# A change to a kernel

A Trainium2 kernel in raw Bass. Each change is traced through the code before it is run; then its result is given, and at the end why.

## The inputs

The reference program's inputs, by name, type and shape:

~~~text
x: float32 [3125, 128]
src: int32 [100000]
dst: int32 [100000]
edge_type_8: int32 [100000]
L0_gnn_W1: float32 [128, 128]
L0_gnn_b1: float32 [128]
L0_gnn_g1: float32 [128]
L0_gnn_beta1: float32 [128]
L0_gnn_W2: float32 [128, 128]
L0_gnn_b2: float32 [128]
L0_gnn_g2: float32 [128]
L0_gnn_beta2: float32 [128]
L0_gnn_W3: float32 [128, 128]
L0_gnn_b3: float32 [128]
L0_gnn_g3: float32 [128]
L0_gnn_beta3: float32 [128]
L1_gnn_W: float32 [128, 128]
L1_gnn_b: float32 [128]
L2_gnn_eps: float32 [1]
L2_gnn_W1: float32 [128, 128]
L2_gnn_b1: float32 [128]
L2_gnn_g1: float32 [128]
L2_gnn_beta1: float32 [128]
L2_gnn_W2: float32 [128, 128]
L2_gnn_b2: float32 [128]
L2_gnn_g2: float32 [128]
L2_gnn_beta2: float32 [128]
L3_gnn_W1: float32 [8, 128, 256]
L3_gnn_root1: float32 [128, 256]
L3_gnn_b1: float32 [256]
L3_gnn_W2: float32 [8, 256, 128]
L3_gnn_root2: float32 [256, 128]
L3_gnn_b2: float32 [128]
~~~

## The kernel

This version passes the check below. Parts that the changes do not touch are left out, as marked.

~~~python
from contextlib import ExitStack
import concourse.bass as bass
from concourse import mybir
ALU = mybir.AluOpType
ACT = mybir.ActivationFunctionType
AX = mybir.AxisListType
F32 = mybir.dt.float32
F16 = mybir.dt.float16
I32 = mybir.dt.int32
U32 = mybir.dt.uint32
P = 128
EPS = 1e-5
REL = 8
WA, WA_LOG2 = 16, 4
WR, WR_LOG2 = 64, 6
REGS = 32
POOL_SHARE = (2, 5)
WORDS = 8
FIELDS = 8
AHEAD = 4
LEAD = 8
FX = 1024.0
ROWS_FIRST = 8
EARLY = 3
class Mark:
    def __init__(self, sem):
        self.sem, self.n = sem, 0
    def up(self, by=1):
        self.n += by
        return self.n
def turn_table(nb, solo):
    pieces, freed, at = [], [("act", 0)] * 6, {"act": 0, "dve": 0}
    for i in range(nb):
        for j0, n in [(i, 1)] + [(j, min(8, nb - j)) for j in range(i + 1, nb, 8)]:
            k = len(pieces)
            pa, pb = 2 * k % 6, (2 * k + 1) % 6
            p = dict(i=i, j0=j0, n=n, pa=pa, pb=pb, free_a=freed[pa], free_b=freed[pb])
# ... lines 38 to 48 left out
def gnn_stack(nc, io, out):
    N, D = io["x"].shape
    E = io["src"].shape[0]
    NB = -(-N // P)
    NP = NB * P
    FULL = N // P
    TAILN = N - FULL * P
    T = -(-E // P)
    TB = -(-T // P)
    TFULL = (E // P) // P
    TROWS = E // P - TFULL * P
    TREST = E - (E // P) * P
    TLAST = T - TFULL * P
    NWA = -(-N // WA)
    JA = T + NWA - 1
    JR = T + -(-N // WR) - 1
    H = io["L3_gnn_W1"].shape[2]
    HB = H // P
    CH = 512
    NCH = -(-NP // CH)
    chunk = [(c * CH, min(CH, NP - c * CH)) for c in range(NCH)]
    quads = [range(b, min(b + 4, NB)) for b in range(0, NB, 4)]
    NQ = len(quads)
    G = WR * REL // P
    GN = P // REL
    NW4 = NB * P // WR
    WPB = P // WR
    RR = REL + 1
    GB = WPB * G
    ctx = ExitStack()
    with ctx:
        def sem(name):
            return ctx.enter_context(nc.semaphore(name))
        def sb(name, shape, dt, where=None):
            return (where or ctx).enter_context(nc.sbuf_tensor(name, shape, dt))
        banks = ctx.enter_context(nc.psum_tensor("banks", [P, 8, CH], F32))
# ... lines 85 to 102 left out
        scr_w = nc.dram_tensor("scr_windows", [1, JR], I32, kind="Internal").ap()
        scr_t = nc.dram_tensor("scr_tiles", [1, JR], I32, kind="Internal").ap()
        scr_l = nc.dram_tensor("scr_last", [T], I32, kind="Internal").ap()
        scr_i = nc.dram_tensor("scr_index", [P, 2, T], I32, kind="Internal").ap()
        scr_c = nc.dram_tensor("scr_code", [P, JR], F32, kind="Internal").ap()
        table1 = nc.dram_tensor("table1", [NP, 2 * D], F16, kind="Internal").ap()
        table2 = nc.dram_tensor("table2", [NP * REL, 2 * D], F16, kind="Internal").ap()
        ROW_NAMES = ["L0_gnn_b1", "L0_gnn_g1", "L0_gnn_beta1", "L0_gnn_b2", "L0_gnn_g2", "L0_gnn_beta2",
                     "L0_gnn_b3", "L0_gnn_g3", "L0_gnn_beta3", "L1_gnn_b", "L3_gnn_b2"]
        ROW = {name: rows[:, k, :] for k, name in enumerate(ROW_NAMES)}
        COL_NAMES = ["L2_gnn_b1", "L2_gnn_g1", "L2_gnn_beta1", "L2_gnn_b2", "L2_gnn_g2", "L2_gnn_beta2"]
        COL = {name: colp[:, k:k + 1] for k, name in enumerate(COL_NAMES)}
        adj_ctx = ExitStack()
        adj = sb("adj", [P, NB, NP], F16, adj_ctx)
        flat = adj[:, :, :].rearrange("p b n -> p (b n)").bitcast(F32)
        carved = [0]
        def carve(shape, dt=F32):
# ... lines 120 to 127 left out
            if dt != F32:
                v = v.bitcast(dt)
            if len(shape) == 3:
                v = v.rearrange("p (a b) -> p a b", b=shape[2])
            if len(shape) == 4:
                v = v.rearrange("p (a b c) -> p a b c", b=shape[2], c=shape[3])
            assert carved[0] <= NB * NP // 2
# ... lines 135 to 137 left out
        NWORD = -(-JA // FIELDS)
        NGATE = -(-JA // 4)
# ... lines 140 to 152 left out
        S_LO, S_HI, TYPE, D_LO, D_HI, TILE = 0, 1, 2, (3, 5), (4, 6), 7
        piece = carve([P, 8, TB, P // 2], F16)
        NPICK = 5
# ... lines 156 to 169 left out
        LG = 4
        NLO, NHI, NWIN = 8, 8, 8
        AHEAD_LO, AHEAD_HI = 5, 6
        NC = NB * WA
        NG_LO = -(-JA // LG)
# ... lines 175 to 180 left out
        dense = ExitStack()
        split = sb("split", [P, NB, 2, D], F16, dense)
        hT = split[:, :, :, :].rearrange("p b s d -> p (b s d)").bitcast(F32)
        weights = sb("weights", [P, 7, D], F32, dense)
        deg = sb("deg", [P, NB], F32, dense)
        dinv = sb("dinv", [P, NB], F32, dense)
        W_NAMES = ["L0_gnn_W1", "L0_gnn_W2", "L0_gnn_W3", "L1_gnn_W", "L2_gnn_W1", "L2_gnn_W2"]
        WT = {name: weights[:, k, :] for k, name in enumerate(W_NAMES)}
# ... lines 189 to 191 left out
        NG, NSTG, NHOT = 16, 6, 6
        NPAIR = 3
# ... lines 194 to 227 left out
        PRODUCTS = ((1, 0), (0, 1), (0, 0))
        W2C = REL * D
        assert W2C == 2 * CH
        x_in, param_in, prev_in, plan_out, weight_in = (
            sem(n) for n in ("x_in", "param_in", "prev_in", "plan_out", "weight_in"))
        tab_in = [sem(f"tab_in{i}") for i in range(3)]
        list_in, l3_in, table1_out, final_out = (sem(n) for n in ("list_in", "l3_in", "table1_out", "final_out"))
        table2_out = [sem(f"table2_out{i}") for i in range(2)]
        gathered = [sem(f"gathered{i}") for i in range(NG)]
        PARAMS = 16 * (len(ROW_NAMES) + len(COL_NAMES) + HB + 1)
# ... lines 238 to 273 left out
        PICKS = [(0, a0, min(CH, JA - a0)) for a0 in range(0, JA, CH)]
        NADJ = len(PICKS)
        PICKS += [(1, a0, min(CH, JR - a0)) for a0 in range(0, JR, CH)]
        NREL = len(PICKS) - NADJ
        SUMS_OF = ({0: [S_LO], 1: [S_HI], 2: [D_LO[0], D_HI[0]], 3: [TILE]},
                   {1: [TYPE], 2: [D_LO[1], D_HI[1]], 3: [TILE]})
        def by_pool(g):
            return g * POOL_SHARE[0] % POOL_SHARE[1] < POOL_SHARE[0]
        def steps_of(g):
            return range(g * LG, min((g + 1) * LG, JA))
        pool_groups = [g for g in range(NG_LO) if by_pool(g)]
        low_at, made = {}, {True: 0, False: 0}
        for g in range(NG_LO):
            made[by_pool(g)] += len(steps_of(g))
            low_at[g] = made[by_pool(g)]
        TURNS = [turn_table(NB, 0), turn_table(NB, 18)]
        AGG = {"L0_1": 0, "L0_2": 1, "L0_3": 2, "L1": 3, "L2": 4}
        def flip(v, n):
            return v[:, 0:n * P].rearrange("p (n q) -> p n q", q=P)
        def bcast(row, n):
            return row.unsqueeze(1).broadcast_to([P, n, D])
        def percol(col):
            return col.unsqueeze(2).broadcast_to([P, col.shape[1], D])
        SQUARES = []
        SQUARES.append(("W1", bank[6], [sq1[:, c:c + H] for c in range(0, RR * H, H)]))
        SQUARES.append(("B1", bank[7], [sqb]))
        for q in range(2):
            SQUARES.append((f"w2{q}", bank[7 - q],
                            [sq2[:, h * W2C + q * CH:h * W2C + (q + 1) * CH] for h in range(HB)]))
        SQUARES.append(("R2", bank[7], [sqr]))
        NB_ODD, NB_EVEN = NB // 2, NB - NB // 2
        FRONT = 4
        def final_by_act(b):
            return b < 4 * FRONT or (b - 4 * FRONT) % (7 - FRONT) == 0
        def slots_of(w):
            mine = ((0,), (1, 3), (1, 3)) if w % 2 == 0 else ((0, 1), (3,), (0, 1, 3))
            return mine + (w + 1 + (w + 1) // 2, 2 * (w + 1) - (w + 1) // 2)
        def final_place(b):
            k, n, first = (b, FRONT, 0) if b < 4 * FRONT else (b - 4 * FRONT, 7 - FRONT, FRONT)
            at = k // n * P
            return (b - n if k >= n else None), bank[first + k % n][:, at:at + D]
        LATE = 4 * EARLY
        LATE_ODD = NB_ODD - LATE // 2
        NORM_ACT_LAST = 2 * LATE_ODD + NB_ODD + LATE_ODD + NB_ODD
        NORM_DVE_LAST = 2 * (NB - LATE_ODD) + NB + NB_EVEN + (NB - LATE_ODD) + NB_EVEN
        assert NCH == NQ
        block = ctx.enter_context(nc.Block())
        @block.sync
        def _(e):
            for i, name in enumerate(["src", "dst", "edge_type_8"]):
                e1 = io[name]
                n0 = TFULL * P * P
                e.dma_start(tab_i[:, i, 0:TFULL, :], e1[0:n0].rearrange("(b q e) -> q b e", q=P, e=P)).then_inc(tab_in[i], 16)
                if i == 0:
                    e.wait_ge(cleared, 3)
                e.dma_start(tab_i[0:TROWS, i, TFULL, :],
                            e1[n0:n0 + TROWS * P].rearrange("(q e) -> q e", e=P)).then_inc(tab_in[i], 16)
                e.dma_start(tab_i[TROWS:TROWS + 1, i, TFULL, 0:TREST],
                            e1[n0 + TROWS * P:E].rearrange("(q e) -> q e", q=1)).then_inc(tab_in[i], 16)
            e.dma_start(xres[:, 0:FULL, :], io["x"][0:FULL * P, :].rearrange("(b p) d -> p b d", p=P)).then_inc(x_in, 16)
            e.dma_start(xres[0:TAILN, FULL, :], io["x"][FULL * P:N, :]).then_inc(x_in, 16)
            e.wait_ge(index_set, 3)
            e.dma_start(scr_i, out_i[:, :, :]).then_inc(last_out, 16)
            e.dma_start(scr_l[0:TFULL * P].rearrange("(b q) -> q b", q=P), last_i[:, 0:TFULL],
                        allow_slow_non_contiguous=True).then_inc(last_out, 16)
            e.dma_start(scr_l[TFULL * P:T].rearrange("(q b) -> q b", b=1), last_i[0:TLAST, TFULL:TFULL + 1],
                        allow_slow_non_contiguous=True).then_inc(last_out, 16)
            for c in range(NREL):
                _, a0, n = PICKS[NADJ + c]
                e.wait_ge(rows_set, c + 1)
                e.dma_start(scr_c[:, a0:a0 + n], out_c[:, 0:n]).then_inc(plan_out, 16)
                e.dma_start(scr_w[:, a0:a0 + n], rows_i[:, 0, 0:n]).then_inc(plan_out, 16)
                e.dma_start(scr_t[:, a0:a0 + n], rows_i[:, 1, 0:n]).then_inc(plan_out, 16)
            gate_regs = [e.alloc_register(f"gate{i}") for i in range(REGS)]
            least = e.alloc_register("least_free")
            e.wait_ge(gates_set, 1)
            for g in range(NGATE):
                if g % REGS == 0:
                    n = min(REGS, NGATE - g)
                    e.load(gate_regs[0:n], gate_row[:, g:g + n])
                e.reg_alu(least, gate_regs[g % REGS], 1, ALU.max)
                e.wait_ge(window_free, least)
                e.sem_inc(gate, 1)
            e.wait_ge(selfed, 1)
            for k, name in enumerate(W_NAMES):
                e.dma_start(weights[:, k, :], io[name]).then_inc(weight_in, 16)
            e.wait_ge(summed, NCH * 5)
            e.wait_ge(plan_out, 48 * NREL)
            e.wait_ge(last_out, 48)
            e.dma_start(index[:, :, :], scr_i).then_inc(list_in, 16)
            e.dma_start(code_r[:, :], scr_c).then_inc(list_in, 16)
            e.dma_start(win, scr_w).then_inc(list_in, 16)
            e.dma_start(tile_row, scr_t).then_inc(list_in, 16)
            e.dma_start(last_row, scr_l.rearrange("(a t) -> a t", a=1)).then_inc(list_in, 16)
            e.dma_start(w1_r[:, 0:REL, :], io["L3_gnn_W1"].rearrange("r k o -> k r o")).then_inc(l3_in, 16)
            e.dma_start(w1_r[:, REL, :], io["L3_gnn_root1"]).then_inc(l3_in, 16)
            for h in range(HB):
                e.dma_start(w2_r[:, h, 0:REL, :],
                            io["L3_gnn_W2"][:, h * P:h * P + P, :].rearrange("r k o -> k r o")).then_inc(l3_in, 16)
            e.dma_start(w2_r[:, :, REL, :], io["L3_gnn_root2"].rearrange("(h k) o -> k h o", k=P)).then_inc(l3_in, 16)
            for i, quad in enumerate(quads):
                q0, q1 = quad[0], quad[-1] + 1
                e.wait_ge(split_lo, NQ * 5 + i + 1)
                e.dma_start(table1[q0 * P:q1 * P, :].rearrange("(b p) f -> p b f", p=P),
                            split[:, q0:q1, :, :].rearrange("p b q d -> p b (q d)")).then_inc(table1_out, 16)
            last_regs = [e.alloc_register(f"last_use{i}") for i in range(REGS)]
            def relay(which):
                for t in range(T):
                    u = t + LEAD - NG
                    if u >= 0 and t + LEAD < T:
                        if u % REGS == 0:
                            n = min(REGS, T - NG - u)
                            e.load(last_regs[0:n], last_row[:, u:u + n])
                        e.reg_alu(least, last_regs[u % REGS], 1, ALU.max)
                        e.wait_ge(staged_edges[which], least)
                        e.sem_inc(slot_free[which], 1)
                    e.wait_ge(gathered[t % NG], 16 * (which * (-(-(T - t % NG) // NG)) + t // NG + 1))
                    e.sem_inc(landed[which], 1)
            e.wait_ge(list_in, 80)
            relay(0)
            for nb in range(NB):
                s = nb % 2
                e.wait_ge(tab_low, 2 * nb + 2)
                e.dma_start(table2[nb * P * REL:(nb + 1) * P * REL, :].rearrange("(p r) f -> p (r f)", r=REL),
                            parts[:, s, :, :].rearrange("p r d -> p (r d)")).then_inc(table2_out[s], 16)
            relay(1)
            n_dve, n_act = 0, 0
            for i, quad in enumerate(quads):
                q0, q1 = quad[0], quad[-1] + 1
                n_act += sum(final_by_act(b) for b in quad)
                n_dve += sum(not final_by_act(b) for b in quad)
                e.wait_ge(norm_dve, NORM_DVE_LAST + n_dve)
                e.wait_ge(norm_act, NORM_ACT_LAST + n_act)
                if i < NQ - 1:
                    e.dma_start(out[q0 * P:q1 * P, :].rearrange("(b p) d -> p b d", p=P),
                                xres[:, q0:q1, :]).then_inc(final_out, 16)
                else:
                    if q0 < FULL:
                        e.dma_start(out[q0 * P:FULL * P, :].rearrange("(b p) d -> p b d", p=P),
                                    xres[:, q0:FULL, :]).then_inc(final_out, 16)
                    e.dma_start(out[FULL * P:N, :], xres[0:TAILN, FULL, :]).then_inc(final_out, 16)
            e.wait_ge(final_out, 16 * (NQ + (quads[-1][0] < FULL)))
        @block.tensor
        def _(e):
            e.wait_ge(ident8_set, 1)
            e.wait_ge(pieces_set, 1)
            for b in range(TB):
                rws = P if b < TFULL else TLAST
                at = slice(b % 4 * P, b % 4 * P + rws)
                for q in (S_LO, S_HI):
                    e.matmul(bank[4 + b // 4][:, at], piece[0:rws, q, b, :], ident16[0:rws, 0:rws],
# ... lines 425 to 470 left out
            def turn(t):
                pieces, freed = TURNS[t], {"act": back_act[t], "dve": back_dve[t]}
                def count(b):
                    last = [p for p in pieces if p["i"] == b][-1]["row_done"]
                    e.wait_ge(back_act[t], last["act"])
                    if last["dve"]:
                        e.wait_ge(back_dve[t], last["dve"])
                    for h in range(NB):
                        m = e.matmul(bank[7][:, b:b + 1], adj[:, h, b * P:b * P + P], ones16[:, :],
                                     start=(h == 0), stop=(h == NB - 1))
                    if b == NB - 1:
                        m.then_inc(counted[t], 1)
                for p in pieces:
                    i, j0, n = p["i"], p["j0"], p["n"]
                    if j0 == i and i:
                        counts_due = i - 1
                    for who, value in (p["free_a"], p["free_b"]):
                        if value:
                            e.wait_ge(freed[who], value)
                    va, vb = bank[p["pa"]].bitcast(F16), bank[p["pb"]].bitcast(F16)
                    for m in range(n):
                        j = j0 + m
                        w = e.transpose(va[:, m * P:m * P + P], adj[:, i, j * P:j * P + P], ident16[:, :])
                    if j0 != i:
                        for m in range(n):
                            j = j0 + m
                            w = e.transpose(vb[:, m * P:m * P + P], adj[:, j, i * P:i * P + P], ident16[:, :])
                    w.then_inc(turned[t], 1)
                    if j0 + n == NB and i:
                        count(i - 1)
                count(NB - 1)
            def aggregate(a, follow, eps=False):
                for k in range(ROWS_FIRST):
                    if k % 4 == 0:
                        e.wait_ge(split_lo, NQ * a + k // 4 + 1)
                    for s in range(2):
                        for c, (c0, n) in enumerate(chunk):
                            if k == 0 and s == 0 and a in (1, 2, 4):
                                e.wait_ge(proj_read, NQ * (a - 1) + c + 1)
                            e.matmul(bank[c][:, 0:n], split[:, k, s, :], adj[:, k, c0:c0 + n],
                                     start=(k == 0 and s == 0), stop=False)
                for c, (c0, n) in enumerate(chunk):
                    for k in range(ROWS_FIRST, NB):
                        if c == 0 and k % 4 == 0:
                            e.wait_ge(split_lo, NQ * a + k // 4 + 1)
                        for s in range(2):
                            m = e.matmul(bank[c][:, 0:n], split[:, k, s, :], adj[:, k, c0:c0 + n],
                                         start=False, stop=(k == NB - 1 and s == 1))
                            if eps and k == NB - 1 and s == 0:
                                for b in quads[c]:
                                    e.matmul(bank[c][:, b % 4 * P:b % 4 * P + P], xres[:, b, :], weights[:, 6, :],
                                             start=False, stop=False, skip_group_check=True)
                    m.then_inc(summed, 1)
                    if c:
                        follow(a, c - 1)
                follow(a, NCH - 1)
            def project(a, i):
                W = WT[f"L0_gnn_W{a + 1}"] if a < 3 else weights[:, 6, :]
                if a == 3 and i == 0:
                    e.wait_ge(w_set, 1)
                e.wait_ge(z_act, NCH * a + i + 1)
                for b in quads[i]:
                    m = e.matmul(bank[i][:, b % 4 * P:b % 4 * P + P], zT[:, b * P:b * P + P], W, start=True, stop=True)
                m.then_inc(projected, 1)
            def first_mlp(a, c):
                c0, n = chunk[c]
                e.wait_ge(z_act, NCH * a + c + 1)
                e.matmul(bank[c][:, 0:n], WT["L2_gnn_W1"], zT[:, c0:c0 + n], start=True, stop=True).then_inc(mlp_sum, 1)
            e.wait_ge(selfed, 1)
            turn(0)
            last = TURNS[0][-1]["row_done"]
            e.wait_ge(back_act[0], last["act"])
            e.wait_ge(back_dve[0], last["dve"])
            e.wait_ge(weight_in, 16 * len(W_NAMES))
            for a in range(3):
                aggregate(a, project)
            e.wait_ge(proj_read, NQ * 3)
            turn(1)
            last = TURNS[1][-1]["row_done"]
            e.wait_ge(back_act[1], last["act"])
            e.wait_ge(back_dve[1], last["dve"])
            e.wait_ge(degree_read[1], 1)
            e.transpose(bank[7][:, 0:P], WT["L1_gnn_W"], ident[:, :]).then_inc(w_turned, 1)
            aggregate(3, project)
            e.wait_ge(eps_set, 1)
            aggregate(4, first_mlp, eps=True)
            for c, (c0, n) in enumerate(chunk):
                if c % 4 == 0:
                    e.wait_ge(mlp_relu, c // 4 + 1)
                e.matmul(bank[c][:, 0:n], WT["L2_gnn_W2"], hT[:, c0:c0 + n], start=True, stop=True).then_inc(mlp_sum, 1)
            cur = zT[:, :]
            e.wait_ge(mlp_relu, 4)
            for b in range(NB):
                m = e.transpose(bank[b // 4 % 7][:, b % 4 * P:b % 4 * P + P], cur[:, b * P:b * P + P], ident[:, :])
                if b % 4 == 3 or b == NB - 1:
                    m.then_inc(mlp_turned, 1)
            def scatter(which):
                base = which * JR
                for j in range(JR):
                    e.wait_ge(staged_edges[which], j + 1)
                    e.wait_ge(hot_set, base + j + 1)
                    if j >= NPAIR:
                        e.wait_ge(accumulated, base + j - NPAIR + 1)
                    ps = pair[j % NPAIR]
                    for g in range(G):
                        for q, (a, b) in enumerate([(D, 2 * D + 1), (0, D)]):
                            m = e.matmul(ps[:, g * CH // 2:g * CH // 2 + b - a], hot[:, j % NHOT, g * P:g * P + P],
                                         edge[:, j % NSTG, a:b], start=(q == 0), stop=(q == 1), skip_group_check=True)
                            if q == 0:
                                e.matmul(ps[:, g * CH // 2 + D + 1:(g + 1) * CH // 2], hot[:, j % NHOT, g * P:g * P + P],
                                         edge[:, j % NSTG, 0:CH // 2 - D - 1], start=True, stop=True, skip_group_check=True)
                    m.then_inc(scattered, 1)
                    if which == 0 and j >= REGS:
                        between(j - REGS)
            starts = [0, RR, 14, 16, 24]
            bits = {starts[i] + p: (i, p) for i, (_, _, pieces) in enumerate(SQUARES) for p in range(len(pieces))}
            def between(t):
                if t in bits:
                    i, p = bits[t]
                    _, to, pieces = SQUARES[i]
                    if t == 0:
                        e.wait_ge(squared, 4)
                        e.wait_ge(ones_set, 1)
                    if p == 0 and i >= 2:
                        e.wait_ge(bound_set, {2: 2, 3: 1, 4: 3}[i])
                    v = pieces[p]
                    e.matmul(to[:, 0:v.shape[1]], ones_all[:, :], v, start=(p == 0), stop=(p == len(pieces) - 1),
                             skip_group_check=True).then_inc(square_sum, 1)
            def turn_rows(nb):
                g0 = nb * GB
                for h in range(2):
                    e.wait_ge(row_scaled, nb + 1)
                    if nb:
                        e.wait_ge(row_low, 2 * (nb - 1) + h + 1)
                    for q in range(4):
                        m = e.transpose(bank[h][:, q * P:q * P + P], sums_g[:, g0 + 4 * h + q, 0:D], ident[:, :])
                    m.then_inc(row_turned, 1)
                if nb:
                    e.wait_ge(x_low, nb)
                e.transpose(bank[2][:, 0:P], xres[:, nb, :], ident[:, :]).then_inc(x_turned, 1)
            def hidden(nb):
                s = nb % 2
                e.wait_ge(row_low, 2 * nb + 2)
                e.wait_ge(x_low, nb + 1)
                if nb:
                    e.wait_ge(hid_relu, HB * nb)
                for o in range(HB):
                    for i, (wq, zq) in enumerate(PRODUCTS):
                        for r in range(RR):
                            m = e.matmul(bank[3][:, o * P:o * P + P], w1p[:, wq, r, o * P:o * P + P], rowT[:, s, zq, r, :],
                                         start=(i == 0 and r == 0), stop=(i == 2 and r == RR - 1), skip_group_check=True)
                m.then_inc(hid_sum, 1)
# ... lines 623 to 708 left out
            def gather(which, table):
                if which:
                    e.wait_ge(staged_edges[0], JR)
                for t in range(T):
                    s = t % NG
                    if t >= NG:
                        e.wait_ge(slot_free[which], t - NG + 1)
                    e.indirect_dma_start(
                        gath[:, (t + 1) % NG, :], None, table,
                        bass.IndirectOffsetOnAxis(ap=index[:, which, t:t + 1].bitcast(U32), axis=0)).then_inc(gathered[s], 16)
# ... lines 719 to 730 left out
                                  ident[a:a + WR, a:a + WR].unsqueeze(1).broadcast_to([WR, G, WR])).then_inc(place_set, 1)
                    e.wait_ge(place_set, a // WR * WPB + w + 1)
            for s in range(2):
                e.wait_ge(table2_out[s], 16 * ((NB - s + 1) // 2))
            gather(1, table2)
            e.wait_ge(inv_set, 2)
            for w in range(NW4):
                e.tensor_scalar(sums[:, w, 2, 0:D], sums[:, w, 2, 0:D], inv[:, w * G + 2:w * G + 3], None,
                                ALU.mult).then_inc(scaled_pool, 1)
        @block.scalar
        def _(e):
            for k, name in enumerate(ROW_NAMES):
                e.dma_start(rows[:, k, :],
                            io[name].rearrange("(a d) -> a d", a=1).broadcast_to([P, D])).then_inc(param_in, 16)
            for k, name in enumerate(COL_NAMES):
                e.dma_start(colp[:, k:k + 1], io[name].rearrange("(d a) -> d a", a=1)).then_inc(param_in, 16)
            for h in range(HB):
                e.dma_start(colp[:, 8 + h:9 + h],
                            io["L3_gnn_b1"][h * P:h * P + P].rearrange("(d a) -> d a", a=1)).then_inc(param_in, 16)
            e.dma_start(colp[:, 10:11],
                        io["L2_gnn_eps"].rearrange("(a d) -> a d", a=1).broadcast_to([P, 1])).then_inc(param_in, 16)
            dst2 = io["dst"][0:(E // P) * P].rearrange("(t e) -> t e", e=P)[:, P - 1:P]
            e.wait_ge(cleared, 4)
            e.dma_start(prev_i[1:P, 0:1], dst2[0:P - 1, :], allow_slow_non_contiguous=True).then_inc(prev_in, 16)
            for b in range(1, TB):
                n = min(P, T - b * P)
                e.dma_start(prev_i[0:n, b:b + 1], dst2[b * P - 1:b * P - 1 + n, :],
                            allow_slow_non_contiguous=True).then_inc(prev_in, 16)
            e.wait_ge(tiles_turned, 1)
            e.activation(out_i[:, 0, :], pair[2][:, 0:T], ACT.Copy).then_inc(index_set, 1)
            e.activation(out_i[:, 1, :], pair[3][:, 0:T], ACT.Copy).then_inc(index_set, 1)
            e.wait_ge(ends_set, 1)
            for c, (k, a0, n) in enumerate(PICKS):
                for b in range(TB):
                    np_ = c * TB + b
                    if np_ >= NPICK:
                        e.wait_ge(picked, np_ - NPICK + 1)
                    e.activation(pick[:, 2 * (np_ % NPICK), 0:n], steps16[:, a0:a0 + n], ACT.Abs,
                                 bias=span[:, 2 * k, b:b + 1], scale=1.0).then_inc(picked_abs, 1)
            for i in range(NWIN):
                b = (i + 1) % NWIN
                if b == 1:
                    e.wait_ge(sums_read, len(PICKS) - 1)
                if b == 4:
                    e.wait_ge(sums_read, len(PICKS))
                e.activation(bank[b][:, 0:NC], steps16[:, 0:NC], ACT.Copy, scale=0.0).then_inc(window_free, 1)
            e.wait_ge(planned, NADJ)
            e.wait_ge(last_out, 48)
            e.wait_ge(plan_out, 48 * NREL)
            e.wait_ge(ends_row, 1)
            end_regs = [e.alloc_register(f"window_end{i}") for i in range(REGS)]
            least = e.alloc_register("least_crossed")
            for w in range(NWA):
                k = w % REGS
                if k == 0:
                    n = min(REGS, NWA - w)
                    e.load(end_regs[0:n], end_row[:, w:w + n])
                e.reg_alu(least, end_regs[k], 1, ALU.max)
                e.wait_ge(crossed, least)
                v = bank[(w + 1) % NWIN][:, 0:NC]
                e.activation(adj[:, :, w * WA:(w + 1) * WA], v.rearrange("p (h n) -> p h n", n=WA), ACT.Copy).then_inc(evicted, 1)
                if w < NWA - NWIN:
                    e.wait_ge(evicted, w + 1)
                    e.activation(v, v, ACT.Copy, scale=0.0).then_inc(window_free, 1)
            roots, splits, normals = Mark(root_set), Mark(split_hi), Mark(norm_act)
            def turn(t):
                for k, p in enumerate(TURNS[t]):
                    i, j0, n = p["i"], p["j0"], p["n"]
                    if "act" in (p["a"], p["b"]):
                        e.wait_ge(turned[t], k + 1)
                    if p["a"] == "act":
                        e.activation(adj[:, j0:j0 + n, i * P:i * P + P], flip(bank[p["pa"]].bitcast(F16), n),
                                     ACT.Copy).then_inc(back_act[t], 1)
                    if p["b"] == "act":
                        e.activation(adj[:, i, j0 * P:(j0 + n) * P], bank[p["pb"]].bitcast(F16)[:, 0:n * P],
                                     ACT.Copy).then_inc(back_act[t], 1)
            def sqrt(n):
                e.wait_ge(var_set, roots.n + 1)
                e.activation(root[:, 1, 0:n], root[:, 0, 0:n], ACT.Sqrt).then_inc(root_set, 1)
                roots.up()
            def split_high(src, quad, scale):
                q0, q1 = quad[0], quad[-1] + 1
                e.activation(split[:, q0:q1, 0, :], src[:, q0:q1, :],
                             ACT.Copy if isinstance(scale, float) else ACT.Identity, scale=scale).then_inc(split_hi, 1)
                splits.up()
            def z_rows(a, chunks, unscale_):
                func = ACT.Copy if isinstance(unscale_, float) else ACT.Identity
                for c in chunks:
                    c0, n = chunk[c]
                    e.wait_ge(summed, NCH * a + c + 1)
                    e.activation(zT[:, c0:c0 + n], bank[c][:, 0:n], func, scale=unscale_).then_inc(z_act, 1)
            def normalize(dst, src, quad):
                for b in quad:
                    if b % 2:
                        e.activation(dst[:, b, :], src[:, b, :], ACT.Identity, bias=nmr[:, b:b + 1],
                                     scale=rstd[:, b:b + 1]).then_inc(norm_act, 1)
                        normals.up()
            turn(0)
            sqrt(NB)
            for i, quad in enumerate(quads):
                e.wait_ge(pre_split, i + 1)
                split_high(znode, quad, small[:, 0:1])
            dves = 0
            for layer in (1, 2, 3):
                z_rows(layer - 1, range(EARLY), small[:, 2 * layer - 1:2 * layer])
                sqrt(LATE)
                z_rows(layer - 1, range(EARLY, NCH), small[:, 2 * layer - 1:2 * layer])
                if layer < 3:
                    for i in range(EARLY):
                        e.wait_ge(pre_split, NQ * layer + i + 1)
                        split_high(znode, quads[i], small[:, 2 * layer:2 * layer + 1])
                sqrt(NB - LATE)
                if layer < 3:
                    e.wait_ge(normed, 2 * layer)
                    for i in range(EARLY, NQ):
                        normalize(znode, znode, quads[i])
                        e.wait_ge(pre_split, NQ * layer + i + 1)
                        split_high(znode, quads[i], small[:, 2 * layer:2 * layer + 1])
                    dves += NB - LATE_ODD
                else:
                    dves += NB
            e.wait_ge(normed, 6)
            turn(1)
            sqrt(NB)
            e.wait_ge(normed, 7)
            for quad in quads:
                normalize(xres, znode, quad)
                dves += sum(b % 2 == 0 for b in quad)
                e.wait_ge(norm_dve, dves)
                e.wait_ge(norm_act, normals.n)
                split_high(xres, quad, FX)
            z_rows(3, range(EARLY), 1.0 / FX)
            sqrt(LATE)
            z_rows(3, range(EARLY, NCH), 1.0 / FX)
            for i in range(EARLY):
                dves += len(quads[i])
                e.wait_ge(norm_dve, dves)
                split_high(xres, quads[i], FX)
# ... lines 869 to 919 left out
            def between(t):
                if t == 34:
                    e.wait_ge(bound_set, 6)
                    e.activation(bound[:, 12:16], bound[:, 8:12], ACT.Sqrt).then_inc(bound_root, 1)
                elif t == 38:
                    e.wait_ge(scale_set, 1)
                    e.activation(w1p[:, 0, :, :].rearrange("p r o -> p (r o)"), w1[:, :], ACT.Identity,
                                 scale=scales[:, 0, 0:1]).then_inc(w_high, 1)
                elif t == 54:
                    e.wait_ge(w_low, RR)
                    e.activation(w2p[:, 0, :, :, :], w2_r[:, :, :, :], ACT.Identity, scale=scales[:, 0, 2:3]).then_inc(w_high, 1)
# ... lines 931 to 940 left out
            def turn_rows(nb):
                s = nb % 2
                for h in range(2):
                    v = bank[h][:, :].rearrange("p (r n) -> p r n", n=WR)
                    hi = rowT[:, s, 0, 0:REL, h * WR:(h + 1) * WR]
                    e.wait_ge(row_turned, 2 * nb + h + 1)
                    if h == 0 and nb >= 2:
                        e.wait_ge(hid_sum, nb - 1)
                    e.activation(hi, v, ACT.Copy).then_inc(row_high, 1)
                e.wait_ge(x_turned, nb + 1)
                e.activation(rowT[:, s, 0, REL, :], bank[2][:, 0:P], ACT.Copy, scale=FX).then_inc(x_high, 1)
            def hidden(nb):
                s = nb % 2
                e.wait_ge(hid_sum, nb + 1)
                if nb:
                    e.wait_ge(hid_low, nb)
                for o in range(HB):
                    e.activation(h32[:, o, :], bank[3][:, o * P:o * P + P], ACT.Relu, bias=unscale[:, 4 + o:5 + o],
                                 scale=unscale[:, 0:1]).then_inc(hid_relu, 1)
                e.wait_ge(hid_relu, HB * (nb + 1))
                if nb >= 2:
                    e.wait_ge(root_sum, nb - 1)
                e.activation(hTp[:, s, 0, :, :], h32[:, :, :], ACT.Copy).then_inc(hid_high, 1)
            def table_rows(nb):
                s = nb % 2
                for y in range(2):
                    rows2 = parts[:, s, 8 * y:8 * y + 8, :].rearrange("p (r q) d -> p r q d", q=2)
                    e.wait_ge(tab_sum, 2 * nb + y + 1)
                    if nb >= 2 and y == 0:
                        e.wait_ge(table2_out[s], 16 * (nb // 2))
                    e.activation(rows2[:, :, 0, :], bank[4 + y].rearrange("p (r d) -> p r d", d=D), ACT.Identity,
                                 scale=unscale[:, 2:3]).then_inc(tab_high, 1)
# ... lines 973 to 987 left out
            def final_rows(b0, b1):
                for b in range(b0, b1):
                    if final_by_act(b):
                        e.activation(xres[:, b, :], final_place(b)[1], ACT.Identity,
                                     bias=nmr[:, b:b + 1], scale=rstd[:, b:b + 1]).then_inc(norm_act, 1)
# ... lines 993 to 999 left out
        def _(e):
# ... lines 1001 to 1018 left out
            def low_high(v, lo, hi):
                e.wait_ge(own_dve, own.n)
                e.tensor_scalar(v_i[:, 1, :, :], v, P - 1, None, ALU.bitwise_and).then_inc(own_dve, 1)
                a = own.up()
                e.wait_ge(own_dve, a)
                e.tensor_copy(piece[:, lo, :, :], v_i[:, 1, :, :]).then_inc(own_dve, 1)
                own.up()
                e.tensor_tensor(piece[:, hi, :, :], v, v_i[:, 1, :, :], ALU.subtract).then_inc(own_dve, 1)
                own.up()
# ... lines 1028 to 1068 left out
            def expand(c):
                k, a0, n = PICKS[c]
                W = (WA, WR)[k]
                sets = bank[4 * (c % 2):4 * (c % 2) + 4]
                st = steps[:, a0:a0 + n]
                PLACE, GE, IN, WIN, X, Y = (exp_f[:, i, 0:n] for i in range(6))
# ... lines 1075 to 1117 left out
                        e.tensor_tensor(win_pad[32:33, :, :], turn_i[32:33, :, :],
                                        weight[32:33, :].unsqueeze(1).broadcast_to([1, NWORD, FIELDS]),
                                        ALU.mult).then_inc(own_dve, 1)
                        e.wait_ge(own_dve, own.up())
                        e.tensor_reduce(word_f[32:33, :], win_pad[32:33, :, :], AX.X, ALU.add).then_inc(own_dve, 1)
                        e.wait_ge(own_dve, own.up())
                        e.tensor_copy(word_row, word_f[32:33, :]).then_inc(words_set, 1)
                else:
                    if c > NADJ:
                        e.wait_ge(plan_out, 48 * (c - NADJ))
                    e.tensor_scalar(rows_i[:, 1, 0:n], sets[3][0:1, 0:n], 1.0, None, ALU.add).then_inc(own_dve, 1)
                    own.up()
                    e.scalar_tensor_tensor(out=X, in0=sets[1][:, 0:n], scalar=float(WR), in1=PLACE, op0=ALU.mult,
                                           op1=ALU.add).then_inc(sums_read, 1)
                    e.wait_ge(own_dve, at_in)
                    e.wait_ge(sums_read, c + 1)
                    e.scalar_tensor_tensor(out=GE, in0=X, scalar=1.0, in1=IN, op0=ALU.add, op1=ALU.mult).then_inc(own_dve, 1)
                    e.wait_ge(own_dve, own.up())
                    e.tensor_scalar(out_c[:, 0:n], GE, -1.0, None, ALU.add).then_inc(own_dve, 1)
                    own.up()
                    e.tensor_copy(rows_i[:, 0, 0:n], WIN[0:1, :]).then_inc(rows_set, 1)
            for c, (k, a0, n) in enumerate(PICKS):
                for b in range(TB):
                    np_ = c * TB + b
                    s = np_ % NPICK
                    e.wait_ge(picked_abs, np_ + 1)
                    e.tensor_scalar(pick[:, 2 * s + 1, 0:n], pick[:, 2 * s, 0:n], span[:, 2 * k + 1, b:b + 1], None,
                                    ALU.is_lt).then_inc(picked_hot, 1)
                    if b == NPICK - 1 and c:
                        expand(c - 1)
            expand(len(PICKS) - 1)
            e.wait_ge(picked, TB * len(PICKS))
            e.wait_ge(plan_out, 48 * NREL)
            e.wait_ge(last_out, 48)
            e.memset(adj[:, :, NWA * WA:NP], 0.0).then_inc(pad_zero, 1)
            e.wait_ge(iotas_set, 2)
            def high_hot(j):
                if j < JA:
                    if j >= NHI:
                        e.wait_ge(crossed, j - NHI + 1)
                    e.tensor_scalar(hi_hot[:, j % NHI, :], iota[:, :], code[:, j:j + 1], None,
                                    ALU.is_equal).then_inc(high, 1)
            def low_hots(g):
                if g < NG_LO and not by_pool(g):
                    if g >= NLO:
                        e.wait_ge(crossed, (g - NLO + 1) * LG)
                    for j in steps_of(g):
                        e.tensor_scalar(lo_hot[:, g % NLO, j % LG, :], minus_iota[:, :], nlo[:, j:j + 1], None,
                                        ALU.is_equal).then_inc(low_dve, 1)
            for g in range(AHEAD_LO):
                low_hots(g)
            for j in range(AHEAD_HI):
                high_hot(j)
            for g in range(NG_LO):
                low_hots(g + AHEAD_LO)
                for j in steps_of(g):
                    high_hot(j + AHEAD_HI)
            e.wait_ge(evicted, NWA)
            e.wait_ge(pad_zero, 1)
            for b in range(NB):
                a = e.tensor_tensor(adj[:, b, b * P:b * P + P], adj[:, b, b * P:b * P + P], ident16[:, :], ALU.add)
            a.then_inc(selfed, 1)
            regs = [e.alloc_register(f"window{i}") for i in range(REGS)]
            variances, highs, lows = Mark(var_set), Mark(split_hi), Mark(split_lo)
            projections, normals, normal_acts, norms = Mark(projected), Mark(norm_dve), Mark(norm_act), Mark(normed)
            def turn(t):
                for k, p in enumerate(TURNS[t]):
                    i, j0, n = p["i"], p["j0"], p["n"]
                    if "dve" in (p["a"], p["b"]):
                        e.wait_ge(turned[t], k + 1)
                    if p["a"] == "dve":
                        e.tensor_copy(adj[:, j0:j0 + n, i * P:i * P + P],
                                      flip(bank[p["pa"]].bitcast(F16), n)).then_inc(back_dve[t], 1)
                    if p["b"] == "dve":
                        e.tensor_copy(adj[:, i, j0 * P:(j0 + n) * P],
                                      bank[p["pb"]].bitcast(F16)[:, 0:n * P]).then_inc(back_dve[t], 1)
            def take_degrees(t):
                e.wait_ge(counted[t], 1)
                e.tensor_copy(deg[:, :], bank[7][:, 0:NB]).then_inc(degree_read[t], 1)
                e.wait_ge(degree_read[t], 1)
            def rsqrt(to, var, eps):
                n = to.shape[1]
                v, r = root[:, 0, 0:n], root[:, 1, 0:n]
                e.tensor_scalar(v, var, eps, None, ALU.add).then_inc(var_set, 1)
                e.wait_ge(root_set, variances.up())
                e.reciprocal(to, r).then_inc(own_dve, 1)
                e.wait_ge(own_dve, own.up())
                e.tensor_tensor(r, to, to, ALU.mult).then_inc(own_dve, 1)
                e.wait_ge(own_dve, own.up())
                e.tensor_tensor(r, r, v, ALU.mult).then_inc(own_dve, 1)
                e.wait_ge(own_dve, own.up())
                e.tensor_scalar(r, r, -0.5, 1.5, ALU.mult, ALU.add).then_inc(own_dve, 1)
                e.wait_ge(own_dve, own.up())
                e.tensor_tensor(to, to, r, ALU.mult).then_inc(own_dve, 1)
                e.wait_ge(own_dve, own.up())
            def stats_of(src, quad, at):
                for b in quad:
                    e.wait_ge(own_dve, at[b])
                    e.bn_stats(stats[:, b, :], src[:, b, :]).then_inc(own_dve, 1)
                    own.up()
                e.wait_ge(own_dve, own.n)
                for b in quad:
                    e.bn_aggr(mv[:, b, :], stats[:, b, :]).then_inc(own_dve, 1)
                    own.up()
            def norm_params(b0=0, b1=NB):
                e.wait_ge(own_dve, own.n)
                rsqrt(rstd[:, b0:b1], mv[:, b0:b1, 1], EPS)
                e.scalar_tensor_tensor(out=nmr[:, b0:b1], in0=mv[:, b0:b1, 0], scalar=-1.0, in1=rstd[:, b0:b1],
                                       op0=ALU.mult, op1=ALU.mult).then_inc(normed, 1)
                e.wait_ge(normed, norms.up())
            def normalize(dst, src, quad, both=True):
                for b in quad:
                    if b % 2 and both:
                        normal_acts.up()
                    else:
                        e.tensor_scalar(dst[:, b, :], src[:, b, :], rstd[:, b:b + 1], nmr[:, b:b + 1], ALU.mult,
                                        ALU.add).then_inc(norm_dve, 1)
                        normals.up()
            def split_low(src, quad, scale):
                q0, q1 = quad[0], quad[-1] + 1
                e.wait_ge(split_hi, highs.up())
                e.scalar_tensor_tensor(out=split[:, q0:q1, 1, :], in0=src[:, q0:q1, :], scalar=scale,
                                       in1=split[:, q0:q1, 0, :], op0=ALU.mult, op1=ALU.subtract).then_inc(split_lo, 1)
                lows.up()
            def power_scale(k, top):
                e.wait_ge(own_dve, own.n)
                e.tensor_scalar(small[:, k:k + 1], top, 2.0 ** -100, 2.0 ** 110, ALU.max, ALU.min).then_inc(own_dve, 1)
                e.wait_ge(own_dve, own.up())
                e.tensor_scalar(smalli[:, 0:1], small[:, k:k + 1].bitcast(I32), 0x7F800000, None,
                                ALU.bitwise_and).then_inc(own_dve, 1)
                e.wait_ge(own_dve, own.up())
                e.tensor_scalar(small[:, k + 1:k + 2], smalli[:, 0:1].bitcast(F32), 2.0 ** -14, None,
                                ALU.mult).then_inc(own_dve, 1)
                e.wait_ge(own_dve, own.up())
                e.reciprocal(small[:, k:k + 1], small[:, k + 1:k + 2]).then_inc(own_dve, 1)
                own.up()
# ... lines 1254 to 1400 left out
            for i, quad in enumerate(quads):
                b0, n = quad[0], len(quad)
                e.wait_ge(mlp_turned, i + 1)
                e.tensor_tensor(xres[:, b0:b0 + n, :], xres[:, b0:b0 + n, :],
# ... lines 1405 to 1415 left out
            def one_hot(which, j):
                s, base = j % NHOT, which * JR
                if base + j >= NHOT:
                    e.wait_ge(scattered, base + j - NHOT + 1 if j >= NHOT else base)
                e.tensor_scalar(hot[:, s, :], iota_r[:, :], code_r[:, j:j + 1], None, ALU.is_equal).then_inc(hot_set, 1)
# ... lines 1421 to 1448 left out
            SUMMED = {}
            total = 0
            for name, _, pieces in SQUARES:
                total += len(pieces)
                SUMMED[name] = total
            def between(t):
# ... lines 1455 to 1537 left out
            def scale_rows(nb):
                g0 = nb * GB
                e.tensor_tensor(sums_g[:, g0:g0 + GB, 0:D], sums_g[:, g0:g0 + GB, 0:D],
                                inv[:, g0:g0 + GB].unsqueeze(2).broadcast_to([P, GB, D]), ALU.mult).then_inc(row_scaled, 1)
# ... lines 1542 to 1545 left out
            def turn_rows(nb):
                s = nb % 2
                for h in range(2):
                    v = bank[h][:, :].rearrange("p (r n) -> p r n", n=WR)
                    hi, lo = (rowT[:, s, q, 0:REL, h * WR:(h + 1) * WR] for q in range(2))
                    e.wait_ge(row_high, 2 * nb + h + 1)
                    e.tensor_tensor(lo, v, hi, ALU.subtract).then_inc(row_low, 1)
                e.wait_ge(x_high, nb + 1)
                e.scalar_tensor_tensor(out=rowT[:, s, 1, REL, :], in0=bank[2][:, 0:P], scalar=FX, in1=rowT[:, s, 0, REL, :],
                                       op0=ALU.mult, op1=ALU.subtract).then_inc(x_low, 1)
            def hidden(nb):
                s = nb % 2
                e.wait_ge(hid_high, nb + 1)
                e.tensor_tensor(hTp[:, s, 1, :, :], h32[:, :, :], hTp[:, s, 0, :, :], ALU.subtract).then_inc(hid_low, 1)
            def table_rows(nb):
                s = nb % 2
                for y in range(2):
                    rows2 = parts[:, s, 8 * y:8 * y + 8, :].rearrange("p (r q) d -> p r q d", q=2)
                    e.wait_ge(tab_high, 2 * nb + y + 1)
                    e.scalar_tensor_tensor(out=rows2[:, :, 1, :], in0=bank[4 + y].rearrange("p (r d) -> p r d", d=D),
                                           scalar=unscale[:, 2:3], in1=rows2[:, :, 0, :], op0=ALU.mult,
                                           op1=ALU.subtract).then_inc(tab_low, 1)
                e.wait_ge(root_sum, nb + 1)
                e.scalar_tensor_tensor(out=root_out[:, nb, :], in0=bank[6][:, 0:P], scalar=unscale[:, 1:2],
                                       in1=ROW["L3_gnn_b2"], op0=ALU.mult, op1=ALU.add).then_inc(root_read, 1)
# ... lines 1571 to 1587 left out
            def add_slots(w):
                for g in slots_of(w)[1]:
                    if g == 1:
                        e.wait_ge(scaled_act, slots_of(w)[3])
                    else:
                        e.wait_ge(scaled_pool, w + 1)
                    e.scalar_tensor_tensor(out=sums[:, w, g, 0:D], in0=sums[:, w, g, 0:D],
                                           scalar=inv[:, w * G + g:w * G + g + 1], in1=sums[:, w, g - 1, 0:D],
                                           op0=ALU.mult, op1=ALU.add).then_inc(slots_added, 1)
            def final_stats(b):
                e.wait_ge(placed, b + 1)
                e.bn_stats(stats[:, b, :], final_place(b)[1]).then_inc(stats_read, 1)
                e.wait_ge(stats_read, b + 1)
                e.bn_aggr(mv[:, b, :], stats[:, b, :]).then_inc(own_dve, 1)
                own.up()
# ... lines 1603 to 1615 left out
_INS = ['x', 'src', 'dst', 'edge_type_8'] + [f"L0_gnn_{p}{i}" for i in (1, 2, 3) for p in ("W", "b", "g", "beta")] + \
# ... lines 1617 to 1619 left out
def kernel(**inputs):
# ... lines 1621 to 1626 left out
    for name in _INS:
        a = _np.ascontiguousarray(inputs[name])
        arrays[f"in_{name}_dram"] = a
        io[name] = nc.dram_tensor(f"in_{name}_dram", a.shape, _mybir.dt.from_np(a.dtype), kind="ExternalInput").ap()
    x = arrays["in_x_dram"]
    out = nc.dram_tensor("out_0_dram", x.shape, _mybir.dt.from_np(x.dtype), kind="ExternalOutput").ap()
# ... lines 1633 to 1636 left out
~~~

## The check

Each version is built for the chip and then run in the instruction-level simulator with its race detector on. The run must end, and the outputs must be finite and agree with the reference within bounds. A version can fail by a data race, a semaphore race, a deadlock, NaN or inf, wrong values, a read of memory that it has not written, or a refusal by the build. The simulator fills memory that was never written with NaN and refuses most reads of bytes that still belong to an earlier tile.

## Change 1, to the kernel above

~~~diff
--- before.py
+++ after.py
@@ -355,6 +355,8 @@
                 e.wait_ge(window_free, least)
                 e.sem_inc(gate, 1)
             e.wait_ge(selfed, 1)
+            e.dma_start_transpose(split[:, 0, :, :], adj[:, 0, 0:256]).then_inc(weight_in, 16)
+            e.wait_ge(weight_in, 16)
             for k, name in enumerate(W_NAMES):
                 e.dma_start(weights[:, k, :], io[name]).then_inc(weight_in, 16)
             e.wait_ge(summed, NCH * 5)
@@ -541,7 +543,7 @@
             last = TURNS[0][-1]["row_done"]
             e.wait_ge(back_act[0], last["act"])
             e.wait_ge(back_dve[0], last["dve"])
-            e.wait_ge(weight_in, 16 * len(W_NAMES))
+            e.wait_ge(weight_in, 16 + 16 * len(W_NAMES))
             for a in range(3):
                 aggregate(a, project)
             e.wait_ge(proj_read, NQ * 3)
~~~

### Trace

1. The hunks.
- Hunk 1 (sync queue): after `e.wait_ge(selfed, 1)`, a DMA transpose reads `adj[:, 0, 0:256]` (F16, 128 partitions, 256 columns) and writes `split[:, 0, :, :]` (F16, [128, 2, 128]). It raises `weight_in` by 16, and sync then waits for 16 before the six weight loads.
- Hunk 2 (tensor queue): the wait on `weight_in` rises from 96 to 16 + 96 = 112.

2. Semaphore count. `W_NAMES` has 6 entries, so the total is now 16 + 6*16 = 112. The sync wait for 16 precedes the issue of any weight load, so only the transpose can meet it. The tensor wait for 112 needs all seven DMAs. Could another engine still wait for 96? No printed line does, and the omitted parts cannot be judged. The printed counts close.

3. Deadlock. Does the transpose wait for something behind it? It needs only `selfed`, raised by DVE after its diagonal additions. Tensor, ACT and DVE enter `turn(0)` without needing `weight_in`. Sync merely loads the weights later. No cycle appears.

4. Operand legality. The element is 2 bytes, the destination is SBUF, there are 128 partitions (a multiple of 16) and the issuer is SP. The Trainium skill's DMA page allows the plain transpose only on HWDGE, only into SBUF and for 2-byte types, all met. The source holds 128*256 = 32768 elements and the destination 128*2*128 = 32768, which fits two 128x128 blocks. The builder's exact shape rule for a 3-D destination is not printed, so a refusal stays possible but unshown. No second transposing DMA appears on a printed line.

5. Are the source bytes written beforehand? ACT evicts windows into `adj`, DVE zeroes the pad, then DVE waits `evicted` at `NWA` and `pad_zero` at 1 and adds the diagonal. `selfed` is raised on the last addition. The same-queue additions for b = 0 touch `adj[:, 0, 0:128]` and precede it on VectorE's strict FIFO. Reads of `adj` after `selfed` therefore see initialized data.

6. Who writes `adj[:, 0, 0:256]` after `selfed`? Tensor also does `e.wait_ge(selfed, 1)` and enters `turn(0)`. The first piece in the printed table is i = 0, j0 = 0, n = 1, with pa = 0 and pb = 1 and no freed wait (value 0). Tensor transposes `adj[:, 0, 0:128]` into bank `pa`, raising `turned[0]` to 1. The owner of part a, ACT or DVE, waits for `turned[0]` at 1 and writes `adj[:, j0:j0 + n, i * P:i * P + P]`, which is `adj[:, 0:1, 0:128]`. The assignment of owner is in omitted lines, but both branches write the same bytes.

7. The next piece is i = 0, j0 = 1, n = min(8, NB-1). Its part b goes to `adj[:, i, j0 * P:(j0 + n) * P]`, starting at column 128, so it covers 128:256. The two pieces overwrite the whole source range of the DMA.

8. Is either write ordered after the DMA read? The chain to the writer is `selfed`, tensor transpose, `turned[0]`, copy. The chain to the DMA is `selfed`, sync issue. They share only `selfed`. DMA completion is published on `weight_in`, first waited on outside sync by tensor after the whole of `turn(0)` and the `back_act`/`back_dve` waits. That wait is too late to hold the copies back. The read and the writes are unordered, with 256 columns at stake on all 128 partitions.

9. Destination side: `split[:, 0, :, :]` is written later by `split_high(znode, quad, ...)` for quad 0, half 0, and by `split_low`, half 1. ACT reaches `split_high` through `turn(0)`, `sqrt(NB)` and `pre_split`; none of the printed waits includes `weight_in`. Tensor's 112 wait guards its reads, not those writes. A second unordered pair is likely, subject to omitted DVE lines. If the DMA landed late, transposed adjacency values would replace the split features, but that is timing dependent.

10. Later trips, last pieces (i = NB-1) and `turn(1)` touch other rows or columns, or come after tensor's 112 wait, so they add no conflict. The weight loads still precede aggregation by that wait.

11. Ranking: the `adj` conflict is present on every schedule, because no semaphore links the transpose's completion with the first write-backs. The `split` overlap comes later. A builder refusal of the transpose shape is the main alternative. The forecast is a data race on `adj[:, 0, 0:256]` between the sync DMA read and the ACT or DVE write-back of `turn(0)`.

Verdict before the run: it fails with a data race (chance of passing: 4 in 100).

### Result

The version failed with a data race.

~~~text
RaceCondition: Single-core race (core 0)
WRITE(adj) without proper synchronization with prior op READ(adj) that updates weight_in to 16, but this WRITE only waited on weight_in >= 0. The prior op is SDMA packets on HWDGE queue of SP (qSPDynamicHW) engines 0,1,2,3,4,5,6,7,8,9,10,11,12,13,14,15 (#20 on engine 0).
Prior Instruction I-821 :  SP DmaTransposeAnt wait:S[selfed]>=1 out=[dt.float16@split_set:[[6400, 128], [128, 2], [1, 128]]] in=[dt.float16@adj_set:[[80000, 128], [1, 256]]] tile_src_rows=16 tile_src_cols=128  update:S[weight_in]+=16
Current Instruction I-93050 : DVE TensorCopy wait:S[turned0]>=1 out=[dt.float16@adj_set:[[80000, 128], [1, 128]]] in=[dt.float16@banks_set:[[8192, 128], [1, 128]]]  update:S[back_dve0]++1
~~~

## Trying a fix

Step 8 found it: I-821's read of `adj` ends in `weight_in` 16, while DVE's I-93050 waited only for `turned0` at 1 (`weight_in` 0). One tensor wait before `turn(0)` holds both copying engines back, and through them step 9's writes to `split`.

~~~diff
--- before.py
+++ after.py
@@ -540,4 +540,5 @@
                 e.matmul(bank[c][:, 0:n], WT["L2_gnn_W1"], zT[:, c0:c0 + n], start=True, stop=True).then_inc(mlp_sum, 1)
             e.wait_ge(selfed, 1)
+            e.wait_ge(weight_in, 16)
             turn(0)
             last = TURNS[0][-1]["row_done"]
~~~

Every write-back of `turn(0)` follows `turned[0]`, now raised only after the transpose has landed. Sync raises `weight_in` further only after its own wait for 16, so the new wait meets no uncounted early increment, and the total stays 112. The transpose needs only `selfed`, so no cycle forms. The remaining risk is a left-out line that likely uses the memory of `split` outside this chain, or a fault in the three-dimensional transpose itself. Chance of passing: 85 in 100.

The patched version passed the check.

The pass confirms that holding the tensor queue back until `weight_in` reaches 16 removes the reported race, though the patched version was not run on a chip. The patch cures the fault and keeps the DMA transpose. It gives up the overlap of that DMA with the first tensor transposes of `turn(0)`, which only read `adj`. Waits for 16 in ACT's and DVE's `turn` could hold just the writers.

## Why change 1 failed

Only the full completion increment says that a transfer has finished, and here every engine that next overwrites its source needs an order after that increment. The first half comes from the Trainium skill's DMA page, the second from the message. Before the change no printed DMA read `adj` here, so `selfed` and `turned[0]` were enough to order the write-backs of `turn(0)`.

On a chip the named pair would put mixed data only into `split` bytes that later `split_high` and `split_low` writes replace before aggregation reads them. Output harm would need the DMA to land after those writes, which is unlikely, though no completion wait excludes it (not run).

The trace in hindsight. The forecast was right. Step 8 decided it: `weight_in` is first waited on outside sync after `turn(0)`, too late to hold the write-backs. Steps 6 and 7 found the overwritten range, of which the message confirms columns 0 to 127. The result settles step 4's doubt, since the build accepted the shape, and step 6's left-out owner is DVE for the diagonal piece. The owner of columns 128 to 255 stays in left-out lines. Step 9's second pair, on `split`, rests partly on left-out lines and is not named by the message. In the patched version the printed writers of `split` come after `turn(0)`, whose pieces are turned only after the tensor queue's wait for 16.

To carry over. When a DMA that reads a live buffer is added, find every engine that next overwrites its source, or reads or overwrites its destination, and check that each is ordered, by its own wait or through another engine's, after the DMA's full completion count. A wait on the issuing queue alone, or a later consumer's wait, does not hold those engines back.
